# A change to a kernel

A Trainium2 kernel in raw Bass. Each change is traced through the code before it is run; then its result is given, and at the end why.

## The inputs

The reference program's inputs, by name, type and shape:

~~~text
x: float32 [1, 128, 256]
ctx_768: float32 [1, 12544, 192]
L0_xattn_Wq: float32 [256, 256]
L0_xattn_bq: float32 [256]
L0_xattn_Wk: float32 [192, 256]
L0_xattn_bk: float32 [256]
L0_xattn_Wv: float32 [192, 256]
L0_xattn_bv: float32 [256]
L0_xattn_W1: float32 [256, 512]
L0_xattn_b1: float32 [512]
L0_xattn_W2: float32 [512, 256]
L0_xattn_b2: float32 [256]
L0_attn_c_attn_w: float32 [256, 768]
L0_attn_c_attn_b: float32 [768]
L0_attn_c_proj_w: float32 [256, 256]
L0_attn_c_proj_b: float32 [256]
L0_ffn_Wg: float32 [256, 8]
L0_ffn_bg: float32 [8]
L0_ffn_W1: float32 [8, 256, 1024]
L0_ffn_b1: float32 [8, 1024]
L0_ffn_W2: float32 [8, 1024, 256]
L0_ffn_b2: float32 [8, 256]
L1_xattn_Wq: float32 [256, 1024]
L1_xattn_Wk: float32 [192, 1024]
L1_xattn_Wv: float32 [192, 1024]
L1_xattn_Wo: float32 [1024, 256]
L1_xattn_bo: float32 [256]
L1_attn_W: float32 [256, 256]
L1_ffn_router_kernel_DE: float32 [256, 8]
L1_ffn_kernel_gating_EDF: float32 [8, 256, 512]
L1_ffn_kernel_up_EDF: float32 [8, 256, 512]
L1_ffn_kernel_down_EFD: float32 [8, 512, 256]
~~~

## The kernel

This version passes the check below. Parts that the changes do not touch are left out, as marked.

~~~python
from contextlib import ExitStack
import numpy as np
import concourse.bass as bass
from concourse import mybir
F32 = mybir.dt.float32
F16 = mybir.dt.float16
ALU = mybir.AluOpType
ACT = mybir.ActivationFunctionType
AX = mybir.AxisListType
P = 128
EPS = 1e-5
H = 16
VS = 32.0
EXP_SHIFT = 8 * 0.6931471805599453
VS16 = float(np.array([VS, VS], np.float16).view(np.float32)[0])
class Settle:
    def __init__(self, engine, sem):
        self.engine, self.sem, self.n = engine, sem, 0
    def __call__(self, ins):
        self.n += 1
        ins.then_inc(self.sem, 1)
        self.engine.wait_ge(self.sem, self.n)
def bc(ap, axis, shape):
    return ap.unsqueeze(axis).to_broadcast(shape)
def by_rows(region, a, n):
    return region[:, 0:a * n].rearrange("p (a n) -> p a n", a=a)
def perceiver_kernel(nc, d, out):
    _, N_TOK, D = d["x"].shape
    _, M, C = d["ctx_768"].shape
    NE = d["L0_ffn_Wg"].shape[1]
# ... lines 31 to 33 left out
    NT = M // P
    CH = 7
    NCH = NT // CH
    assert NT % CH == 0
    CW = CH * C
    MAXC = 448
    MAXB = 2
    CLEN = CH * P
    assert CLEN == MAXB * MAXC
    CB = C - P
    NF, NF1 = F0 // P, F1 // P
    with ExitStack() as ctx:
        def sb(name, shape, dt):
            return ctx.enter_context(nc.sbuf_tensor(name, shape, dt))
        def sem(name):
            return ctx.enter_context(nc.semaphore(name))
# ... lines 50 to 52 left out
        q_all = sb("q_all", [P, 5, H * P], F16)
        q_max, q_one, q_two = (q_all[:, n, :] for n in range(3))
        spare = q_all[:, 3:5, :].rearrange("p a b -> p (a b)")
        scratch = q_all[:, :, :].rearrange("p a b -> p (a b)").bitcast(F32)
# ... lines 57 to 66 left out
        v16 = sb("v16", [P, 2 * 8 * 130], F16)
        cp = wv16[:, 0:2, :].rearrange("p a n -> p (a n)").bitcast(F32).rearrange("p (k n) -> p k n", k=4)
        W = sb("W", [P, 15680], F32)
# ... lines 70 to 73 left out
        att = sb("att", [P, 1024], F32)
# ... lines 75 to 81 left out
        small = sb("small", [P, 400], F32)
        minus_half = sb("minus_half", [P, 1], F32)
        ps = ctx.enter_context(nc.psum_tensor("ps", [P, 8, 512], F32))
# ... lines 85 to 88 left out
        def dram(name, shape, dt=F16):
            return nc.dram_tensor(name, shape, dt, kind="Internal").ap()
        ld_x, ld_bias, ld_w, ld_w2, st_out = (sem(n) for n in ("ld_x", "ld_bias", "ld_w", "ld_w2", "st_out"))
        ld_exp0 = [sem(f"ld_exp0_{e}") for e in range(NE)]
# ... lines 93 to 98 left out
        st_hi, st_low = ([sem(f"st_{part}{n}") for n in range(3)] for part in ("hi", "low"))
        POOL_SPLITS = 4
        COLS_IN, TAIL_IN, GATE_IN = 6 * 16, 13 * 16, 15 * 16
        EARLY = 40
        PROJ_IN = (16, 4 * 16)
        WV_IN = (2 * 16, 4 * 16)
        REST_IN = (3 * 16, 4 * 16)
        dve_own, pool_own = sem("dve_own"), sem("pool_own")
        bk_made = sem("bk_made")
        constants, rows_blank, keys_const = sem("constants"), sem("rows_blank"), sem("keys_const")
# ... lines 109 to 121 left out
        values_summed, values_hi, values_hi_act, values_made = (
            sem(n) for n in ("values_summed", "values_hi", "values_hi_act", "values_made"))
        values0_summed, values0_out = sem("values0_summed"), sem("values0_out")
        sums_read = sem("sums_read")
        scored, exped, low_made, weighed, att_made = (
            sem(n) for n in ("scored", "exped", "low_made", "weighed", "att_made"))
        wo_turned, wo_in, att_parts = sem("wo_turned"), sem("wo_in"), sem("att_parts")
        low_placed = sem("low_placed")
        outT_made, outT_turned = sem("outT_made"), sem("outT_turned")
        tail_blank, cp_blank = sem("tail_blank"), sem("cp_blank")
        sa_centred, sa_exped, sa_turned, sa_copied = (
            sem(n) for n in ("sa_centred", "sa_exped", "sa_turned", "sa_copied"))
        step_pe, step_act, step_dve = sem("step_pe"), sem("step_act"), sem("step_dve")
        gate_in, gate_exped, gate_made, gate_pr = (sem(n) for n in ("gate_in", "gate_exped", "gate_made", "gate_pr"))
        x_made = sem("x_made")
        hid_summed, hid_made, hid_act, exp_summed, exp_added = (
            sem(n) for n in ("hid_summed", "hid_made", "hid_act", "exp_summed", "exp_added"))
        CL, row = {}, 0
        for name, n in (("L0_xattn_bq", 2), ("L0_xattn_bk", 2), ("L0_xattn_bv", 2), ("L0_xattn_b1", 4),
                        ("L0_attn_c_attn_b", 4), ("L0_ffn_b1", NE * F0 // P)):
            CL[name] = row
            row += n
        BR = {name: n for n, name in enumerate(("L0_xattn_b2", "L0_attn_c_attn_b", "L0_attn_c_proj_b",
                                                "L1_xattn_bo", "L0_ffn_bg"))}
        def col(name, i):
            return cols[:, CL[name] + i:CL[name] + i + 1]
        def row_select(name):
            return ident[0:8, BR[name]:BR[name] + 1].to_broadcast([8, P])
        class XA:
            pass
        L0, L1 = XA(), XA()
# ... lines 153 to 184 left out
        SECOND_SHIFT = 8
        L0.gw, L1.gw = 256, 512
        L1.vw, L1.per_bank = 2 * L1.dh + 2, 3
        QUERIES = (1, 2)
        W1_OFF, W2_OFF, CA_OFF = 7616, 8640, 9664
        FIRST = 4
        def half_of(t):
            return int(t >= FIRST)
        def wview(off, a, b):
            return W[:, off:off + a * b].rearrange("p (a b) -> p a b", a=a)
        def v_tile(n):
            w = 8 * L1.vw
            return v16[:, n % 2 * w:(n % 2 + 1) * w].rearrange("p (h c) -> p h c", h=8)
# ... lines 198 to 204 left out
        def heads_of(L, u):
            h = u // (L.hp // 2) * L.hp + u % (L.hp // 2)
            return h, h + L.apart
# ... lines 208 to 225 left out
        def turns_of1():
            turns = [("keys", 0, 0)]
            for b in range(L1.nB):
                if b + 1 < L1.nB:
                    turns.append(("keys", b + 1, 0))
                c, i = L1.blocks[b]
                turns += [("max", c, j) for j in heads_of(L1, i)]
            return turns
        TURNS = (turns_of0(), turns_of1())
        def pairs_of(L):
            pairs, before, last = [], [], {}
            for i, (kind, n, h) in enumerate(TURNS[L.n]):
                if L is L0:
                    pair = i % 4
                else:
                    pair = n % 2 if kind == "keys" else 2 + h % 2
                pairs.append(pair)
                before.append(last.get(pair))
                last[pair] = i
            return pairs, before
        (PAIR0, BEFORE0), (PAIR1, BEFORE1) = pairs_of(L0), pairs_of(L1)
        PAIR, BEFORE = (PAIR0, PAIR1), (BEFORE0, BEFORE1)
        def is_direct(L, h):
            return h // L.apart % 2 == 1
        def among(L, h):
            return h // (2 * L.apart) * L.apart + h % L.apart
        def by_kind(L, t):
            t = t.rearrange("p (a j k) -> p a j k", j=2, k=L.apart)
            return t[:, :, 0, :], t[:, :, 1, :]
        N_RED, N_COP, N_MRG, PREV = {}, {}, {}, {}
# ... lines 256 to 266 left out
        def n_max(L, c, h):
            place = 2 * (h % L.hp % L.apart if L is L0 else 0) + h // L.apart % 2
            return L.n * NCH * H + L.place[c, h // L.hp] * L.hp + place + 1
        def k_part(L, b, part):
            return L.k_parts[2 * ((L.k0 + b) % 3) + part]
        def part_stores(L, c, g=0):
            last = L.k0 + L.place[c, (g + 1) * (L.nI // L.ng) - 1]
            return [16 * ((last - n) // 3 + 1) for n in range(3)]
# ... lines 275 to 294 left out
        VPARTS = ((0, 2), (2, 4), (4, 6), (6, CH))
# ... lines 296 to 302 left out
        def s_bank(i):
            return ps[:, i % 3, :]
        def v_bank(i):
            return ps[:, 3 + i % 2, 0:L1.gw]
        def n_scored1(g, t, j):
            return 2 * NT + (g * NT + t) * 2 + j + 1
        def out_cols(h):
            o = (h % L1.per_bank) * L1.vw
            return ps[:, O1_BANK + h // L1.per_bank, o:o + L1.vw]
        def p_split(part, b, j):
            o = (2 * part + b) * 1024 + j * 512
            return p16_flat[:, o:o + 512]
# ... lines 315 to 318 left out
        EXPERT0 = 2 * (E0_STAGE, E0_VALUES, E0_KEYS, E0_PROBS)
        halves = [t[:, n * (M // 2):(n + 1) * (M // 2)].bitcast(F32) for n in range(2) for t in (ctxT_a_hi, ctxT_a_lo, ctxT_b)]
        EXPERT1 = [r[:, 0:3072] for r in halves] + [W[:, 0:3072], W[:, 3072:6144]]
        wa, wr = by_rows(W[:, 14336:14848], 2, D), by_rows(W[:, 14848:14864], 2, NE)
        sa_attT = scratch[:, 0:2 * P].rearrange("p (a q) -> p a q", a=2)
        ff_hT = scratch[:, 256:256 + 4 * P].rearrange("p (a q) -> p a q", a=4)
        q_half = scratch[:, 0:512].rearrange("p (j a q) -> p j a q", j=2, a=2)
        kT = scratch[:, 512:768].rearrange("p (a q) -> p a q", a=2)
        sa_prob = scratch[:, 768:768 + 2048].rearrange("p (s q) -> p s q", s=H)
        sa_probT = scratch[:, 2816:2816 + 2048].rearrange("p (s q) -> p s q", s=H)
        v_tok = att[:, 512:512 + D + 16]
        per_sum, sa_out = scratch[:, 0:512], scratch[:, 512:1024]
        def sa_slot(h):
            return h % 8 // 2 * 4 + h // 8 * 2 + h % 2
        wT = scratch[0:8, 4480:4480 + P]
        hT2 = [scratch[:, 1024 * n:1024 * (n + 1)].rearrange("p (f q) -> p f q", f=NF) for n in range(2)]
        attT1 = scratch[:, 0:1024].rearrange("p (a q) -> p a q", a=8)
        prob, mask = scratch[:, 0:128], scratch[:, 128:256]
        probT, va_rows = scratch[:, 256:384], scratch[0:1, 384:768]
        fuse = [scratch[:, 1024 * n:1024 * n + NF1 * P].rearrange("p (f q) -> p f q", f=NF1) for n in range(2)]
        sig = [scratch[:, 1024 * n + 512:1024 * n + 512 + NF1 * P] for n in range(2)]
        g_pr, g_w = small[:, 240:248], small[:, 248:256]
        PE_AT, PE_HID, PE_FFN, PE_Q, PE_K, PE_V, PE_SC, PE_SUM, PE_AV, PE_PR = range(1, 11)
        PE_WT, PE_B2, PE_WO, PE_VS, PE_VT, PE_VY = range(11, 17)
        A_K, A_VTOK, A_WT, A_VEXP, A_VT = range(1, 6)
        D_AT, D_HID, D_Q, D_PT, D_ATT, D_VCEN, D_VROWS = range(1, 8)
        def sync(sp):
            def load_blocks(s, region, src):
                a, n = src.shape[0] // P, src.shape[1]
                sp.dma_start(by_rows(region, a, n), src.rearrange("(a p) n -> p a n", p=P)).then_inc(s, 16)
            def load_split(s, region, src):
                n = src.shape[1]
                sp.dma_start(region[:, 0:n], src[0:P, :]).then_inc(s, 16)
                sp.dma_start(region[0:CB, n:2 * n], src[P:C, :]).then_inc(s, 16)
            ctx_dram = d["ctx_768"][0].rearrange("(p t) c -> p (t c)", p=P)
            def load_chunk(c):
                if c >= 3:
                    sp.wait_ge(ctx_hi_cast, c - 2)
                    sp.wait_ge(ctx_split, c - 2)
                sp.dma_start(ctx32[c % 3], ctx_dram[:, c * CW:(c + 1) * CW]).then_inc(ld_ctx[c % 3], 16)
            def store_keys(L, b):
                c, i = L.blocks[b]
                n = L.k0 + b
                rows, ks = slice(i * P, (i + 1) * P), slice(c * CLEN, (c + 1) * CLEN)
                sp.wait_ge(keys_hi, n + 1)
                sp.dma_start(L.dram[0][rows, ks], k_part(L, b, 0)).then_inc(st_hi[n % 3], 16)
                sp.wait_ge(keys_low, n + 1)
                sp.dma_start(L.dram[1][rows, ks], k_part(L, b, 1)).then_inc(st_low[n % 3], 16)
            def wait_stores(L, c, g=0):
                for n, value in enumerate(part_stores(L, c, g)):
                    sp.wait_ge(st_hi[n], value)
                    sp.wait_ge(st_low[n], value)
            def load_keys0(c):
                wait_stores(L0, c)
                if c >= 2:
                    sp.wait_ge(scored, 2 * (c - 1) * CH)
                for r, part in enumerate((0, 1, 0)):
                    src = L0.dram[part][:, c * CLEN:(c + 1) * CLEN].rearrange("(s p) k -> p s k", p=32)
                    sp.dma_start(KW0[c % 2][32 * r:32 * (r + 1), :, :], src).then_inc(ld_keys[c % 2], 16)
            def store_values(c):
                for u, own in enumerate((slice(0, 4 * VT0), slice(4 * VT0, VROW))):
                    sp.wait_ge(values0_out, 4 * c + 2 * u + 2)
                    sp.dma_start(values_dram[c, :, own], v_out[:, own]).then_inc(st_val[u], 16)
            def load_values0(c):
                for u in range(2):
                    sp.wait_ge(st_val[u], 16 * (c + 1))
                if c >= 2:
                    sp.wait_ge(weighed, (c - 1) * CH)
                sp.dma_start(v_in[c % 2], values_dram[c]).then_inc(ld_val[c % 2], 16)
# ... lines 388 to 445 left out
            for i in range(4):
                sp.dma_start(cp[32 * i:32 * i + 16, :, :], proj[i]).then_inc(ld_cp, 16)
            def load_expert0(e):
                load_blocks(ld_exp0[e], EXPERT0[e][0], d["L0_ffn_W1"][e])
                load_blocks(ld_exp0[e], EXPERT0[e][1], d["L0_ffn_W2"][e])
            for c in range(2, NCH):
                load_keys0(c)
                load_values0(c)
            sp.wait_ge(scored, 2 * NT)
            load_expert0(0)
            load_expert0(2)
            sp.wait_ge(weighed, NT)
            load_expert0(1)
            load_expert0(3)
            for e in range(4):
                sp.wait_ge(exp_summed, e + 1)
                load_expert0(e + 4)
            sp.wait_ge(exp_summed, 5)
            load_blocks(ld_w, L1.wq, d["L1_xattn_Wq"])
            load_split(ld_w, L1.wk, d["L1_xattn_Wk"])
            sp.wait_ge(q_projected, 3)
            sp.wait_ge(wk_made, 2)
            load_split(ld_wv, L1.wv, d["L1_xattn_Wv"])
            load_blocks(ld_w2, L1.wo, d["L1_xattn_Wo"])
            def load_part1(e, n):
                name = ("L1_ffn_kernel_gating_EDF", "L1_ffn_kernel_up_EDF", "L1_ffn_kernel_down_EFD")[n]
                load_blocks(ld_exp1[e], EXPERT1[e][:, 1024 * n:1024 * (n + 1)], d[name][e])
            def load_expert1(e):
                for n in range(3):
                    load_part1(e, n)
            for b in range(L1.nB):
                store_keys(L1, b)
# ... lines 478 to 504 left out
        def gpsimd(pool):
            settle = Settle(pool, pool_own)
            def rsqrt_var(k):
                rstd = small[:, 8:9]
                pool.wait_ge(ln_var, k + 1)
                pool.tensor_tensor(rstd, rstd, minus_half[:, :], ALU.pow).then_inc(ln_rstd, 1)
            def split_weights16(w, dst, n, low=None):
                top, rest = w[:, 0:n], w[0:CB, n:2 * n]
                settle(pool.tensor_scalar(top, top, VS, None, ALU.mult))
                settle(pool.tensor_copy(dst[:, 0, :], top))
                settle(pool.tensor_tensor(dst[:, 1, :], top, dst[:, 0, :], ALU.subtract))
                settle(pool.tensor_scalar(rest, rest, VS, None, ALU.mult))
                settle(pool.tensor_copy(dst[0:CB, 2, :], rest))
                settle(pool.tensor_tensor(dst[0:CB, 3, :], rest, dst[0:CB, 2, :], ALU.subtract))
                ins = pool.tensor_copy(dst[CB:P, 2, :], rest)
                if low is not None:
                    ins = pool.tensor_copy(low, dst[0:CB, 3, :])
                return ins
# ... lines 523 to 546 left out
            bk = CL["L0_xattn_bk"]
            pool.tensor_scalar(bk_scaled, cols[:, bk:bk + 2], VS, None, ALU.mult).then_inc(bk_made, 1)
            pool.wait_ge(bk_made, 1)
            for g in range(2):
# ... lines 551 to 588 left out
            rsqrt_var(2)
            pool.wait_ge(step_pe, PE_B2)
            pool.memset(q_two[CB:P, :].bitcast(F32), 0.0).then_inc(rows_blank, 1)
            pool.wait_ge(rows_blank, 2)
# ... lines 593 to 626 left out
        def tensor(pe):
            def mm(out_, lhsT, rhs, start, stop, **kw):
                return pe.matmul(out_, lhsT, rhs, start=start, stop=stop, **kw)
            def turn_xn(k, bank):
                pe.wait_ge(ln_xn, k + 1)
                pe.transpose(ps[:, bank, 0:P], xn[:, 0:P], ident[:, :])
                pe.transpose(ps[:, bank, P:2 * P], xn[:, P:2 * P], ident[:, :]).then_inc(ln_turned, 1)
            def project_q(L):
                wq = by_rows(L.wq, 2, L.inner)
                pe.wait_ge(ld_w, PROJ_IN[L.n])
                pe.wait_ge(ln_made, 1 if L is L0 else 4)
                for i in range(L.nI):
                    o = ps[:, 7, i * P:(i + 1) * P] if L is L0 else ps[:, 6 + i // 4, i % 4 * P:(i % 4 + 1) * P]
                    for a in range(2):
                        ins = mm(o, wq[:, a, i * P:(i + 1) * P], xnT[:, a, :], a == 0, a == 1)
                    if L is L0 or i == L.nI - 1:
                        ins.then_inc(q_projected, 1)
            def turn_ab(c, slot):
                c16 = ctx16[c % 4]
                hi, b = (ps[:, 2 * slot + n, :].bitcast(F16) for n in range(2))
                pe.wait_ge(ctx_split, c + 1)
                for t in range(CH):
                    pe.transpose(hi[:, t * P:(t + 1) * P], c16[:, t, 0:P], ident16[:, :])
                for t in range(CH):
                    s = slice(t * P, (t + 1) * P)
                    k = half_of(t)
                    pe.transpose(b[k * CB:(k + 1) * CB, s], c16[:, t, P:C], ident16[:, :])
                    ins = pe.transpose(b[(1 - k) * CB:(2 - k) * CB, s], c16[:, t, C + P:2 * C], ident16[:, :])
                ins.then_inc(ab_turned, 1)
            def turn_lo(c, slot):
                lo = ps[:, 2 * slot, :].bitcast(F16)
                for t in range(CH):
                    ins = pe.transpose(lo[:, t * P:(t + 1) * P], ctx16[c % 4][:, t, C:C + P], ident16[:, :])
                ins.then_inc(lo_turned, 1)
# ... lines 661 to 681 left out
            def value_products(o, k, wv_low, vs):
                ks = slice(k * P, (k + 1) * P)
                mm(o, ctxT_a_hi[:, ks], wv16[:, 0, vs], True, False)
                mm(o, ctxT_a_hi[:, ks], wv16[:, 1, vs], False, False)
                mm(o, ctxT_a_lo[:, ks], wv16[:, 0, vs], False, False)
                mm(o, ctxT_b[:, ks], wv16[:, 2, vs], False, False)
                return mm(o, ctxT_b[:, ks], wv_low[half_of(k % CH)][:, vs], False, True)
            def values0(c, u, slot):
                pe.wait_ge(wv_made, 1)
                a, b = VPARTS[u]
                for t in range(a, b):
                    k = c * CH + t
                    ins = value_products(ps[:, 2 * slot, (t - a) * L0.gw:(t - a + 1) * L0.gw], k, L0.wv_low,
                                         slice(0, L0.gw))
                ins.then_inc(values0_summed, 1)
            def score_pair(L, c, h, slots):
                b = L.place[c, h // L.hp]
                pe.wait_ge(keys_hi, L.k0 + b + 1)
                for n in range(MAXB):
                    for j in range(2):
                        rows, hj = slice(64 * j, 64 * (j + 1)), h + j * L.apart
                        ins = mm(ps[:, 2 * slots[j] + n, 0:MAXC], q_max[rows, hj * P:(hj + 1) * P],
                                 k_part(L, b, 0)[rows, n * MAXC:(n + 1) * MAXC], True, True)
                        if n == MAXB - 1:
                            ins.then_inc(max_scored, 1)
# ... lines 707 to 815 left out
            def attend1():
# ... lines 817 to 820 left out
                for g in range(2):
                    for t in range(NT + 1):
                        if t < NT:
# ... lines 824 to 833 left out
                            if i == FIRST:
                                pe.wait_ge(low_placed, 1)
                            value_products(v_bank(i), t, L1.wv_low, slice(g * L1.gw, (g + 1) * L1.gw)).then_inc(values_summed, 1)
                            if g == 0 and t == 0:
                                pe.wait_ge(q_placed, 2)
# ... lines 839 to 861 left out
            def add_causal(r):
                mm(ps[:, 4 + r, :], ident[:, :], bc(causal[:, :], 1, [P, 4, P]), True, False, skip_group_check=True)
# ... lines 864 to 928 left out
            def hidden0(e):
                b = e % 2
                w1 = by_rows(EXPERT0[e][0], 2, F0)
                pe.wait_ge(ld_exp0[e], 32)
                if e >= 2:
                    pe.wait_ge(hid_made, 2 * (e - 1))
                for k in range(NF // 4):
                    for j in range(4):
                        f = 4 * k + j
                        for a in range(2):
                            ins = mm(ps[:, 2 + 2 * b + k, j * P:(j + 1) * P], w1[:, a, f * P:(f + 1) * P], xnT[:, a, :],
                                     a == 0, a == 1)
                    ins.then_inc(hid_summed, 1)
            def down0(e):
                b = e % 2
                w2 = by_rows(EXPERT0[e][1], NF, D)
                pe.wait_ge(hid_made, 2 * (e + 1))
                if e >= 2:
                    pe.wait_ge(exp_added, e - 1)
                for f in range(NF):
                    ins = mm(ps[:, 6 + b, 0:D], hT2[b][:, f, :], w2[:, f, :], f == 0, f == NF - 1)
                ins.then_inc(exp_summed, 1)
            for e in range(NE + 1):
                if e < NE:
                    hidden0(e)
                if e == 0:
                    pe.wait_ge(gate_made, 1)
                    pe.transpose(ps[0:8, 0, 0:P], g_w, ident[:, :]).then_inc(step_pe, 1)
                if e == 1:
                    pe.wait_ge(step_act, A_WT)
                    mm(ps[:, 1, 0:D], wT, bias2, True, True).then_inc(step_pe, 1)
                if e:
                    down0(e - 1)
            turn_xn(3, 6)
            project_q(L1)
            attend1()
# ... lines 965 to 977 left out
            for a in range(4, 8):
                if a in (4, 7):
                    pe.wait_ge(wo_in, 2 if a == 4 else 3)
                ins = mm(ps[:, 4, 0:D], attT1[:, a, :], wo[:, a, :], False, a == 7)
            ins.then_inc(step_pe, 1)
# ... lines 983 to 1002 left out
            def hidden1(e):
                b = e % 2
                region = EXPERT1[e]
                pe.wait_ge(ld_exp1[e], 48)
                if e >= 2:
                    pe.wait_ge(hid_made, 2 * NE + e - 1)
                for o, w in ((ps[:, 2 + 2 * b, :], by_rows(region[:, 0:1024], 2, F1)),
                             (ps[:, 3 + 2 * b, :], by_rows(region[:, 1024:2048], 2, F1))):
                    for f in range(NF1):
                        for a in range(2):
                            ins = mm(o[:, f * P:(f + 1) * P], w[:, a, f * P:(f + 1) * P], xnT[:, a, :], a == 0, a == 1)
                    ins.then_inc(hid_summed, 1)
            def down1(e):
                b = e % 2
                wdn = by_rows(EXPERT1[e][:, 2048:3072], NF1, D)
                pe.wait_ge(hid_made, 2 * NE + e + 1)
                if e >= 2:
                    pe.wait_ge(exp_added, NE + e - 1)
                for f in range(NF1):
                    ins = mm(ps[:, 6 + b, 0:D], fuse[b][:, f, :], wdn[:, f, :], f == 0, f == NF1 - 1)
                ins.then_inc(exp_summed, 1)
            for e in range(NE + 1):
                if e < NE:
# ... lines 1026 to 1028 left out
        def scalar(act):
            def exp(out_, in_, scale=1.0):
                return act.activation(out_, in_, ACT.Exp, scale=scale)
            def copy_xnT(k, bank):
                act.wait_ge(ln_turned, k + 1)
                act.copy(xnT[:, :, :], ps[:, bank, 0:2 * P].rearrange("p (a b) -> p a b", a=2)).then_inc(ln_made, 1)
            def cast_chunk(c):
                act.wait_ge(ld_ctx[c % 3], 16 * (c // 3 + 1))
                if c >= 4:
                    act.wait_ge(lo_turned, c - 3)
                act.copy(ctx16[c % 4][:, :, 0:C],
                         ctx32[c % 3].rearrange("p (t c) -> p t c", t=CH)).then_inc(ctx_hi_cast, 1)
# ... lines 1041 to 1054 left out
            def copy_maxima(L, c, h, slot):
                banks = 2 if L is L0 else 3
                src = ps[:, 2 * slot:2 * slot + banks, 0:MAXC]
                act.wait_ge(max_scored, n_max(L, c, h if L is L0 else h + 1))
                if m := N_MRG.get((L.n, c, h)):
                    if m > 3:
                        act.wait_ge(max_merged, m - 3)
                    dst = L.copied[m % 3]
                else:
                    dst = L.running[:, among(L, h), :]
                act.copy(dst.rearrange("p (n k) -> p n k", n=banks), src).then_inc(max_copied, 1)
            def values0_copy(c, u, slot):
                a, b = VPARTS[u]
                src = ps[:, 2 * slot, :].rearrange("p (h c) -> p h c", c=L0.dh)
                dst = v_out[:, a * VT0:b * VT0].rearrange("p (h c) -> p h c", c=VW0)
                act.wait_ge(values0_summed, 4 * c + u + 1)
                if c:
                    act.wait_ge(st_val[u // 2], 16 * c)
                act.copy(dst[:, :, 0:L0.dh], src[:, 0:(b - a) * H, :]).then_inc(values0_out, 1)
            def first_pass(L):
                for i, (kind, n, h) in enumerate(TURNS[L.n]):
                    if kind == "ab":
# ... lines 1077 to 1079 left out
                        act.copy(ctxT_a_hi[:, n * CLEN:(n + 1) * CLEN],
                                 ps[:, i % 4 * 2, :].bitcast(F16)[:, 0:CLEN]).then_inc(hi_out, 1)
                    elif kind == "keys":
                        if L is L0 and n == 0:
# ... lines 1084 to 1091 left out
            def load_exp_table():
                exp(small[:, 10:11], minus_half[:, :])
            def attend0():
                first_pass(L0)
                load_exp_table()
                for t in range(NT):
                    for j in range(2):
                        n = 2 * t + j
                        act.wait_ge(scored, n + 1)
                        if t >= 2:
                            act.wait_ge(weighed, t - 1)
                        exp(p_whole[t % 2][:, j * 1024:(j + 1) * 1024].rearrange("p (b k) -> p b k", b=2),
                            ps[:, n % 3 * 2:n % 3 * 2 + 2, :], 1.0 / VS).then_inc(exped, 1)
# ... lines 1105 to 1126 left out
            def gate(k, second):
                act.wait_ge(gate_pr, 1 if k == 0 else 2)
                exp(g_pr, g_pr).then_inc(gate_exped, 1)
                if second:
                    act.wait_ge(gate_pr, 3)
                    exp(g_pr, g_pr).then_inc(gate_exped, 1)
# ... lines 1133 to 1136 left out
            copy_xnT(1, 0)
            act.wait_ge(step_pe, PE_K)
            for a in range(2):
                ins = act.activation(kT[:, a, :], ps[:, 3, a * P:(a + 1) * P], ACT.Identity,
                                     bias=col("L0_attn_c_attn_b", 2 + a))
            ins.then_inc(step_act, 1)
            act.wait_ge(step_pe, PE_V)
            act.copy(v_tok[:, 0:D], ps[:, 2, 0:D]).then_inc(step_act, 1)
            for r in range(4):
                act.wait_ge(sa_centred, r + 1)
                own = sa_prob[:, 4 * r:4 * (r + 1), :]
                exp(own, own).then_inc(sa_exped, 1)
                if r:
                    act.wait_ge(sa_turned, r)
                    act.copy(sa_probT[:, 4 * (r - 1):4 * r, :].rearrange("p n q -> p (n q)"), ps[:, r - 1, :]).then_inc(sa_copied, 1)
            copy_xnT(2, 0)
            gate(0, False)
            def gelu0(e):
                b = e % 2
                for k in range(NF // 4):
                    act.wait_ge(hid_summed, 2 * e + k + 1)
                    if e >= 2:
                        act.wait_ge(exp_summed, e - 1)
                    for j in range(4):
                        f = 4 * k + j
                        ins = act.activation(hT2[b][:, f, :], ps[:, 2 + 2 * b + k, j * P:(j + 1) * P],
                                             ACT.Gelu_apprx_tanh, bias=col("L0_ffn_b1", e * NF + f))
                    ins.then_inc(hid_made, 1)
            for e in range(NE):
                gelu0(e)
                if e == 0:
                    act.wait_ge(step_pe, PE_WT)
                    act.copy(wT, ps[0:8, 0, 0:P]).then_inc(step_act, 1)
            act.wait_ge(ld_w, PROJ_IN[1])
            act.wait_ge(rows_blank, 2)
            wk_b = L1.wk[0:CB, 1024:2048]
            act.activation(L1.wk16[:, 0, :], L1.wk[:, 0:1024], ACT.Copy, scale=VS)
            act.activation(L1.wk16[0:CB, 2, :], wk_b, ACT.Copy, scale=VS)
            act.activation(L1.wk16[CB:P, 2, :], wk_b, ACT.Copy, scale=VS).then_inc(wk_scaled, 1)
            copy_xnT(3, 6)
            act.wait_ge(q_projected, 3)
            act.wait_ge(rows_blank, 3)
            by_head = q_max.rearrange("p (b i j q) -> p b i j q", b=2, i=4, j=2)
            q4 = ps[:, 6:8, :].rearrange("p b (i q) -> p b i q", i=4)
            for j in range(2):
                rows = slice(64 * j, 64 * (j + 1))
                act.activation(by_head[rows, :, :, j, :], q4[rows], ACT.Copy, scale=0.125).then_inc(q_hi, 1)
            attend1()
            for n, (a, b, bank) in enumerate(((0, 4, 3), (4, 7, 0), (7, 8, 1))):
# ... lines 1186 to 1195 left out
            for e in range(NE):
                b = e % 2
                act.wait_ge(hid_summed, 2 * NE + 2 * e + 1)
                if e >= 2:
                    act.wait_ge(hid_made, 2 * NE + e - 1)
                act.activation(sig[b], ps[:, 2 + 2 * b, :], ACT.Silu).then_inc(hid_act, 1)
        def vector(dve):
            settle = Settle(dve, dve_own)
            def ts(out_, a, s1, s2, op0, op1=None):
                if op1 is None:
                    return dve.tensor_scalar(out_, a, s1, None, op0)
                return dve.tensor_scalar(out_, a, s1, s2, op0, op1)
            def tt(out_, a, b, op):
                return dve.tensor_tensor(out_, a, b, op)
            def layernorm(k):
                stats, mv, rstd = small[:, 0:6], small[:, 6:8], small[:, 8:9]
                settle(dve.bn_stats(stats, x[:, :]))
                settle(dve.bn_aggr(mv, stats))
                ts(rstd, mv[:, 1:2], EPS, None, ALU.add).then_inc(ln_var, 1)
                dve.wait_ge(ln_rstd, k + 1)
                ts(xn[:, :], x[:, :], mv[:, 0:1], rstd, ALU.subtract, ALU.mult).then_inc(ln_xn, 1)
            def residual(bank, value, n):
                dve.wait_ge(step_pe, value)
                tt(x[:, :], ps[:, bank, 0:D], x[:, :], ALU.add).then_inc(x_made, 1)
                dve.wait_ge(x_made, n)
            def split_chunk(c):
                whole = ctx32[c % 3].rearrange("p (t c) -> p t c", t=CH)
                dve.wait_ge(ld_ctx[c % 3], 16 * (c // 3 + 1))
                dve.wait_ge(ctx_hi_cast, c + 1)
                tt(ctx16[c % 4][:, :, C:2 * C], whole, ctx16[c % 4][:, :, 0:C], ALU.subtract).then_inc(ctx_split, 1)
            def keys_low_out(L, b, slot):
                n = L.k0 + b
# ... lines 1228 to 1239 left out
            def merge(L, c, h):
                m = N_MRG[L.n, c, h]
                dve.wait_ge(max_copied, N_COP[L.n, c, h])
                if before := N_MRG.get((L.n, PREV[L.n, c, h], h)):
                    dve.wait_ge(max_merged, before)
                own = L.running[:, among(L, h), :]
                tt(own, own, L.copied[m % 3], ALU.max).then_inc(max_merged, 1)
            def first_pass(L):
                turns, first_maxima = TURNS[L.n], maxima1(0)
                for i in range(len(turns) + 2):
                    kind, n, h = turns[i] if i < len(turns) else ("end", 0, 0)
                    if kind == "ab":
# ... lines 1252 to 1254 left out
                        dve.tensor_copy(ctxT_b[:, n * CLEN:(n + 1) * CLEN],
                                        ps[:, i % 4 * 2 + 1, :].bitcast(F16)[:, 0:CLEN]).then_inc(b_out, 1)
                    elif kind == "lo":
                        dve.wait_ge(lo_turned, n + 1)
                        dve.tensor_copy(ctxT_a_lo[:, n * CLEN:(n + 1) * CLEN],
                                        ps[:, i % 4 * 2, :].bitcast(F16)[:, 0:CLEN]).then_inc(lo_out, 1)
                        if n == 0:
                            place_q0()
# ... lines 1263 to 1281 left out
                if L is L0:
# ... lines 1283 to 1295 left out
                    dve.tensor_copy(shift_pair[:, 0:H], shift_hi)
                    tt(shift_pair[:, H:2 * H], mx_all, shift_hi, ALU.subtract).then_inc(shift_made, 1)
                    rows = L.shift_rows
                    dve.wait_ge(shift_turned, 1)
# ... lines 1300 to 1305 left out
            def maxima1(g):
# ... lines 1307 to 1330 left out
                dve.tensor_copy(shift_pair[:, own], hi16)
                tt(shift_pair[:, H + 8 * g:H + 8 * (g + 1)], mx, hi16, ALU.subtract).then_inc(shift_made, 1)
            def add_shifts(g, bank):
                rows, heads = L1.shift_rows, slice(8 * g, 8 * (g + 1))
                dve.wait_ge(shift_turned, 2 + g)
                dve.wait_ge(rows_blank, 3)
                tt(q_two[rows, g * 1024:(g + 1) * 1024].rearrange("p (h q) -> p h q", h=8),
                   bc(ps[rows, bank, 0:P], 1, [32, 8, P]), bc(by16[rows, heads], 2, [32, 8, P]),
                   ALU.mult).then_inc(rows_made, 1)
            def place_q0():
                dve.wait_ge(q_projected, 2)
                dve.wait_ge(cols_made, 1)
                for g in range(2):
                    settle(ts(qT[:, g, :], ps[:, 7, g * P:(g + 1) * P], col("L0_xattn_bq", g), 0.25, ALU.add, ALU.mult))
                    settle(dve.tensor_copy(q_part[:, g, :], qT[:, g, :]))
                    tt(q_rest[:, g, :], qT[:, g, :], q_part[:, g, :], ALU.subtract)
                    tt(q_max[:, g * 1024:(g + 1) * 1024].rearrange("p (h q) -> p h q", h=8),
                       bc(q_part[:, g, :], 1, [P, 8, P]), bc(head16[:, :], 2, [P, 8, P]), ALU.mult).then_inc(q_hi, 1)
            def split_values1(i):
                v4 = v_tile(i)
                vp = v_bank(i).rearrange("p (h c) -> p h c", h=8)
                if i % 2 == 0:
                    dve.wait_ge(values_summed, i + 1)
                    if i >= 2:
                        dve.wait_ge(weighed, NT + i - 1)
                    dve.tensor_copy(v4[:, :, 0:L1.dh], vp).then_inc(values_hi, 1)
                    dve.wait_ge(values_hi, i // 2 + 1)
                else:
                    dve.wait_ge(values_hi_act, i // 2 + 1)
                tt(v4[:, :, L1.dh + 2:L1.vw], vp, v4[:, :, 0:L1.dh], ALU.subtract).then_inc(values_made, 1)
            def normalise0():
                dve.wait_ge(weighed, NT)
                dve.tensor_copy(att[:, 512:1024], ps[:, O0_BANK, :]).then_inc(outT_made, 1)
                dve.wait_ge(outT_turned, 1)
                o = ps[:, T0_BANK, :].rearrange("p (h c) -> p h c", h=H)
                inv = small[:, 16:32]
                settle(ts(inv, o[:, :, L0.dh], VS, None, ALU.mult))
                settle(dve.reciprocal(inv, inv))
                tt(att[:, 0:D].rearrange("p (h c) -> p h c", h=H), o[:, :, 0:L0.dh], bc(inv, 2, [P, H, L0.dh]),
                   ALU.mult).then_inc(att_made, 1)
# ... lines 1371 to 1387 left out
            def divide1():
                inv = small[:, 224:232]
                dve.wait_ge(sums_read, 3)
                settle(dve.reciprocal(inv, inv))
                a = att[:, 0:L1.gw].rearrange("p (h c) -> p h c", h=8)
                tt(a, a, bc(inv, 2, [P, 8, L1.dh]), ALU.mult).then_inc(att_made, 1)
                dve.wait_ge(att_made, 2)
            def attend0():
                first_pass(L0)
                dve.wait_ge(values0_out, 4 * NCH)
                dve.memset(cp, 0.0).then_inc(cp_blank, 1)
                settle(dve.tensor_reduce(quarter, head16[:, :].rearrange("p (a j) -> p j a", j=2), AX.X, ALU.add))
                ts(quarter, quarter, 0.25, None, ALU.mult)
                dve.memset(ones32, 1.0)
                normalise0()
            def attend1():
                first_pass(L1)
                second_maxima = maxima1(1)
                for g in range(2):
                    for t in range(NT):
# ... lines 1408 to 1411 left out
                        for j in range(2):
                            dve.wait_ge(exped, n_scored1(g, t, j))
                            tt(p_split(1, t % 2, j), s_bank(2 * i + j), p_split(0, t % 2, j),
                               ALU.subtract).then_inc(low_made, 1)
                            next(second_maxima, None)
                        if i == NT + 3:
                            divide1()
                    normalise1(g)
            def gate(k, bank, second):
                mxe, tot, rank = small[:, 256:257], small[:, 257:258], small[:, 264:272]
                grid, eq = small[:, 272:336], small[:, 336:400]
                g3, q3 = (t.rearrange("p (e j) -> p e j", e=NE) for t in (grid, eq))
                logits = ps[:, bank, 0:NE]
                dve.wait_ge(gate_in, k + 1)
                settle(dve.tensor_reduce(mxe, logits, AX.X, ALU.max))
                ts(g_pr, logits, mxe, None, ALU.subtract).then_inc(gate_pr, 1)
                dve.wait_ge(gate_exped, k + 1)
                settle(dve.tensor_reduce(tot, g_pr, AX.X, ALU.add))
                settle(dve.reciprocal(tot, tot))
                settle(ts(g_pr, g_pr, tot, None, ALU.mult))
                pj, pe_ = bc(g_pr, 1, [P, NE, NE]), bc(g_pr, 2, [P, NE, NE])
                tt(g3, pj, pe_, ALU.is_gt)
                settle(tt(q3, pj, pe_, ALU.is_equal))
                settle(tt(q3, q3, lower[:, :, :], ALU.mult))
                settle(tt(g3, g3, q3, ALU.add))
                settle(dve.tensor_reduce(rank, g3, AX.X, ALU.add))
                last = ts(rank, rank, 1.5, None, ALU.is_lt)
                if second:
                    settle(dve.tensor_reduce(mxe, g_pr, AX.X, ALU.max))
                    ts(g_pr, g_pr, mxe, None, ALU.subtract).then_inc(gate_pr, 1)
                    dve.wait_ge(gate_exped, 3)
                else:
                    settle(last)
                settle(tt(g_w, g_pr, rank, ALU.mult))
                settle(dve.tensor_reduce(tot, g_w, AX.X, ALU.add))
                if not second:
                    settle(ts(tot, tot, 1e-6, None, ALU.add))
                settle(dve.reciprocal(tot, tot))
                ts(g_w, g_w, tot, None, ALU.mult).then_inc(gate_made, 1)
                dve.wait_ge(gate_made, k + 1)
            def add_expert(e, first):
                b = e % 2
                dve.wait_ge(exp_summed, first + e + 1)
                dve.scalar_tensor_tensor(out=x[:, :], in0=ps[:, 6 + b, 0:D], scalar=g_w[:, e:e + 1], in1=x[:, :],
                                         op0=ALU.mult, op1=ALU.add).then_inc(exp_added, 1)
                dve.wait_ge(exp_added, first + e + 1)
            dve.memset(col_in, 0.0).then_inc(col_blank, 1)
            dve.wait_ge(constants, 1)
            dve.tensor_copy(ident16[:, :], ident[:, :]).then_inc(ident16_made, 1)
            dve.tensor_reduce(by16[:, :], ident[:, :].rearrange("p (a h) -> p h a", h=H), AX.X, ALU.add)
            dve.wait_ge(ld_x, 16)
            layernorm(0)
            split_chunk(0)
            split_chunk(1)
            attend0()
            dve.wait_ge(step_pe, PE_AT)
            ts(sa_attT[:, 0, :], ps[:, 0, 0:P], col("L0_xattn_bv", 0), None, ALU.add)
            ts(sa_attT[:, 1, :], ps[:, 0, P:2 * P], col("L0_xattn_bv", 1), None, ALU.add).then_inc(step_dve, 1)
            dve.wait_ge(step_pe, PE_HID)
            for f in range(4):
# ... lines 1472 to 1480 left out
                             quarter[:, j:j + 1], ALU.add, ALU.mult)
            ins.then_inc(step_dve, 1)
            mx = small[:, 16:32]
            dve.wait_ge(step_pe, PE_SC)
            for r in range(4):
                scores = ps[:, 4 + r, :].rearrange("p (n q) -> p n q", n=4)
                own = mx[:, 4 * r:4 * (r + 1)]
                settle(dve.tensor_reduce(own, scores, AX.X, ALU.max))
                tt(sa_prob[:, 4 * r:4 * (r + 1), :], scores, bc(own, 2, [P, 4, P]), ALU.subtract).then_inc(sa_centred, 1)
            dve.wait_ge(sa_turned, 4)
            dve.tensor_copy(sa_probT[:, 12:16, :].rearrange("p n q -> p (n q)"), ps[:, 3, :]).then_inc(step_dve, 1)
            dve.wait_ge(step_pe, PE_SUM)
            settle(dve.reciprocal(per_sum, ps[:, 4, :]))
            dve.wait_ge(step_pe, PE_AV)
            tt(sa_out, ps[:, 5, :], per_sum, ALU.mult).then_inc(step_dve, 1)
            residual(6, PE_PR, 2)
            layernorm(2)
            gate(0, 1, False)
            residual(1, PE_B2, 3)
            for e in range(NE):
                add_expert(e, 0)
            layernorm(3)
            wk_a, wk_b = L1.wk[:, 0:1024], L1.wk[0:CB, 1024:2048]
            dve.wait_ge(ld_w, PROJ_IN[1])
            dve.wait_ge(wk_scaled, 1)
            dve.scalar_tensor_tensor(out=L1.wk16[:, 1, :], in0=wk_a, scalar=VS, in1=L1.wk16[:, 0, :],
                                     op0=ALU.mult, op1=ALU.subtract)
            for k in range(2):
                ins = dve.scalar_tensor_tensor(out=L1.wk16[k * CB:(k + 1) * CB, 3, :], in0=wk_b, scalar=VS,
                                               in1=L1.wk16[0:CB, 2, :], op0=ALU.mult, op1=ALU.subtract)
            ins.then_inc(wk_made, 1)
            dve.wait_ge(q_hi, 4)
            hi, low = (t.rearrange("p (b i j q) -> p b i j q", b=2, i=4, j=2) for t in (q_max, q_two))
            q4 = ps[:, 6:8, :].rearrange("p b (i q) -> p b i q", i=4)
            for j in range(2):
                rows = slice(64 * j, 64 * (j + 1))
                dve.scalar_tensor_tensor(out=low[0:CB, :, :, j, :], in0=q4[rows], scalar=0.125, in1=hi[rows, :, :, j, :],
                                         op0=ALU.mult, op1=ALU.subtract).then_inc(q_low, 1)
            attend1()
            wsum = small[:, 20:22]
# ... lines 1521 to 1527 left out
            settle(dve.tensor_reduce(tmx, ps[:, 1, 0:P], AX.X, ALU.max))
            ts(prob, ps[:, 1, 0:P], tmx, 1.0 / 16, ALU.subtract, ALU.mult).then_inc(step_dve, 1)
            dve.wait_ge(step_act, A_VEXP)
            settle(dve.tensor_reduce(ttot, prob, AX.X, ALU.add))
# ... lines 1532 to 1539 left out
            settle(dve.reciprocal(spr, spr))
            ts(prob, prob, spr, None, ALU.mult).then_inc(step_dve, 1)
            residual(3, PE_VY, 5)
            layernorm(5)
            gate(1, 1, True)
            for e in range(NE):
                b = e % 2
                dve.wait_ge(hid_act, e + 1)
                dve.wait_ge(hid_summed, 2 * NE + 2 * e + 2)
                if e >= 2:
                    dve.wait_ge(exp_summed, NE + e - 1)
                tt(fuse[b].rearrange("p f q -> p (f q)"), ps[:, 3 + 2 * b, :], sig[b], ALU.mult).then_inc(hid_made, 1)
                if e:
                    add_expert(e - 1, NE)
# ... lines 1554 to 1560 left out
_OUTS = [((1, 128, 256), "float32")]
def kernel(**inputs):
# ... lines 1563 to 1568 left out
    for name in inputs:
        a = _np.ascontiguousarray(inputs[name])
        arrays[f"in_{name}_dram"] = a
        args[name] = nc.dram_tensor(f"in_{name}_dram", a.shape, _mybir.dt.from_np(a.dtype), kind="ExternalInput").ap()
    shape, dtype = _OUTS[0]
    out = nc.dram_tensor("out_0_dram", shape, _mybir.dt.from_np(_np.dtype(dtype)), kind="ExternalOutput").ap()
# ... lines 1575 to 1578 left out
~~~

## The check

Each version is built for the chip and then run in the instruction-level simulator with its race detector on. The run must end, and the outputs must be finite and agree with the reference within bounds. A version can fail by a data race, a semaphore race, a deadlock, NaN or inf, wrong values, a read of memory that it has not written, or a refusal by the build. The simulator fills memory that was never written with NaN and refuses most reads of bytes that still belong to an earlier tile.

## Change 1, to the kernel above

~~~diff
--- before.py
+++ after.py
@@ -134,6 +134,7 @@
         step_pe, step_act, step_dve = sem("step_pe"), sem("step_act"), sem("step_dve")
         gate_in, gate_exped, gate_made, gate_pr = (sem(n) for n in ("gate_in", "gate_exped", "gate_made", "gate_pr"))
         x_made = sem("x_made")
+        w2_cast, w2_split, h_split = (sem(n) for n in ("w2_cast", "w2_split", "h_split"))
         hid_summed, hid_made, hid_act, exp_summed, exp_added = (
             sem(n) for n in ("hid_summed", "hid_made", "hid_act", "exp_summed", "exp_added"))
         CL, row = {}, 0
@@ -331,6 +332,12 @@
         def sa_slot(h):
             return h % 8 // 2 * 4 + h // 8 * 2 + h % 2
         wT = scratch[0:8, 4480:4480 + P]
+        WS = 32.0
+        w2_parts = [[W[:, o:o + 1024].bitcast(F16).rearrange("p (f n) -> p f n", f=NF) for o in homes]
+                    for homes in ((7616, 8640), (9664, 6144))]
+        h_parts = [[scratch[:, o:o + 512].bitcast(F16).rearrange("p (f q) -> p f q", f=NF)
+                    for o in (2048 + 1024 * n, 2560 + 1024 * n)] for n in range(2)]
+        g_s = small[:, 224:232]
         hT2 = [scratch[:, 1024 * n:1024 * (n + 1)].rearrange("p (f q) -> p f q", f=NF) for n in range(2)]
         attT1 = scratch[:, 0:1024].rearrange("p (a q) -> p a q", a=8)
         prob, mask = scratch[:, 0:128], scratch[:, 128:256]
@@ -458,8 +465,10 @@
             load_expert0(1)
             load_expert0(3)
             for e in range(4):
-                sp.wait_ge(exp_summed, e + 1)
-                load_expert0(e + 4)
+                sp.wait_ge(hid_summed, 2 * (e + 1))
+                load_blocks(ld_exp0[e + 4], EXPERT0[e + 4][0], d["L0_ffn_W1"][e + 4])
+                sp.wait_ge(w2_split, e + 1)
+                load_blocks(ld_exp0[e + 4], EXPERT0[e + 4][1], d["L0_ffn_W2"][e + 4])
             sp.wait_ge(exp_summed, 5)
             load_blocks(ld_w, L1.wq, d["L1_xattn_Wq"])
             load_split(ld_w, L1.wk, d["L1_xattn_Wk"])
@@ -941,12 +950,17 @@
                     ins.then_inc(hid_summed, 1)
             def down0(e):
                 b = e % 2
-                w2 = by_rows(EXPERT0[e][1], NF, D)
-                pe.wait_ge(hid_made, 2 * (e + 1))
+                (hi, low), (w_hi, w_low) = h_parts[b], w2_parts[b]
+                o = ps[:, 6 + b, 0:D]
+                pe.wait_ge(w2_split, e + 1)
                 if e >= 2:
                     pe.wait_ge(exp_added, e - 1)
                 for f in range(NF):
-                    ins = mm(ps[:, 6 + b, 0:D], hT2[b][:, f, :], w2[:, f, :], f == 0, f == NF - 1)
+                    if f % 4 == 0:
+                        pe.wait_ge(h_split, 2 * e + f // 4 + 1)
+                    mm(o, hi[:, f, :], w_hi[:, f, :], f == 0, False)
+                    mm(o, hi[:, f, :], w_low[:, f, :], False, False)
+                    ins = mm(o, low[:, f, :], w_hi[:, f, :], False, f == NF - 1)
                 ins.then_inc(exp_summed, 1)
             for e in range(NE + 1):
                 if e < NE:
@@ -1149,6 +1163,13 @@
                 if r:
                     act.wait_ge(sa_turned, r)
                     act.copy(sa_probT[:, 4 * (r - 1):4 * r, :].rearrange("p n q -> p (n q)"), ps[:, r - 1, :]).then_inc(sa_copied, 1)
+            def cast_w2(e):
+                act.wait_ge(ld_exp0[e], 32)
+                if e >= 2:
+                    act.wait_ge(exp_summed, e - 1)
+                act.activation(w2_parts[e % 2][0], by_rows(EXPERT0[e][1], NF, D), ACT.Copy, scale=WS).then_inc(w2_cast, 1)
+            cast_w2(0)
+            cast_w2(1)
             copy_xnT(2, 0)
             gate(0, False)
             def gelu0(e):
@@ -1156,7 +1177,7 @@
                 for k in range(NF // 4):
                     act.wait_ge(hid_summed, 2 * e + k + 1)
                     if e >= 2:
-                        act.wait_ge(exp_summed, e - 1)
+                        act.wait_ge(h_split, 2 * (e - 2) + k + 1)
                     for j in range(4):
                         f = 4 * k + j
                         ins = act.activation(hT2[b][:, f, :], ps[:, 2 + 2 * b + k, j * P:(j + 1) * P],
@@ -1167,6 +1188,8 @@
                 if e == 0:
                     act.wait_ge(step_pe, PE_WT)
                     act.copy(wT, ps[0:8, 0, 0:P]).then_inc(step_act, 1)
+                elif e + 1 < NE:
+                    cast_w2(e + 1)
             act.wait_ge(ld_w, PROJ_IN[1])
             act.wait_ge(rows_blank, 2)
             wk_b = L1.wk[0:CB, 1024:2048]
@@ -1451,8 +1474,9 @@
                 dve.wait_ge(gate_made, k + 1)
             def add_expert(e, first):
                 b = e % 2
+                g = g_w if first else g_s
                 dve.wait_ge(exp_summed, first + e + 1)
-                dve.scalar_tensor_tensor(out=x[:, :], in0=ps[:, 6 + b, 0:D], scalar=g_w[:, e:e + 1], in1=x[:, :],
+                dve.scalar_tensor_tensor(out=x[:, :], in0=ps[:, 6 + b, 0:D], scalar=g[:, e:e + 1], in1=x[:, :],
                                          op0=ALU.mult, op1=ALU.add).then_inc(exp_added, 1)
                 dve.wait_ge(exp_added, first + e + 1)
             dve.memset(col_in, 0.0).then_inc(col_blank, 1)
@@ -1493,12 +1517,34 @@
             settle(dve.reciprocal(per_sum, ps[:, 4, :]))
             dve.wait_ge(step_pe, PE_AV)
             tt(sa_out, ps[:, 5, :], per_sum, ALU.mult).then_inc(step_dve, 1)
+            def split_w2(e):
+                hi, low = w2_parts[e % 2]
+                dve.wait_ge(w2_cast, e + 1)
+                dve.scalar_tensor_tensor(out=low, in0=by_rows(EXPERT0[e][1], NF, D), scalar=WS, in1=hi, op0=ALU.mult,
+                                         op1=ALU.subtract).then_inc(w2_split, 1)
+            def split_hidden(e, k):
+                own = slice(4 * k, 4 * (k + 1))
+                hi, low = (t[:, own, :] for t in h_parts[e % 2])
+                dve.wait_ge(hid_made, 2 * e + k + 1)
+                if e >= 2:
+                    dve.wait_ge(exp_summed, e - 1)
+                settle(dve.tensor_copy(hi, hT2[e % 2][:, own, :]))
+                tt(low, hT2[e % 2][:, own, :], hi, ALU.subtract).then_inc(h_split, 1)
+            split_w2(0)
             residual(6, PE_PR, 2)
             layernorm(2)
             gate(0, 1, False)
-            residual(1, PE_B2, 3)
+            ts(g_s, g_w, 1.0 / WS, None, ALU.mult)
             for e in range(NE):
-                add_expert(e, 0)
+                for k in range(2):
+                    split_hidden(e, k)
+                if e + 1 < NE:
+                    split_w2(e + 1)
+                if e == 1:
+                    residual(1, PE_B2, 3)
+                if e:
+                    add_expert(e - 1, 0)
+            add_expert(NE - 1, 0)
             layernorm(3)
             wk_a, wk_b = L1.wk[:, 0:1024], L1.wk[0:CB, 1024:2048]
             dve.wait_ge(ld_w, PROJ_IN[1])
~~~

### Trace

1. Hunks in order.
 - New semaphores w2_cast, w2_split and h_split.
 - New views: `w2_parts` in W at 7616, 8640, 9664 and 6144 (1024 fp32 words each), `h_parts` in scratch words 2048-4095, and `g_s = small[:, 224:232]`.
 - Sync: expert e+4 loads W1 after `hid_summed >= 2(e+1)` and W2 after `w2_split >= e+1`.
 - PE: `down0` becomes three fp16 products per f into bank 6+b.
 - ACT: `cast_w2`, and `gelu0` now waits on h_split.
 - DVE: `split_w2`, `split_hidden`, `g_s`, a moved `residual(1, PE_B2, 3)`, and `add_expert` one trip late.

2. Shapes. hT2 is [P, NF, P] over 1024 words, so NF = 8. D = 256, so W2 is 8*256 = 2048 elements, and 1024 fp32 words hold 2048 fp16 values. An h part is 512 words = 1024 fp16 = 8*128. The matmul takes fp16 with fp16 on both sides, K = 128, N = 256. These operands are legal. A flat view is bitcast and then rearranged, as elsewhere in the code.

3. Scratch overlap. hT2 uses words 0-2047. h_parts b=0 is 2048-2559 and 2560-3071; b=1 is 3072-3583 and 3584-4095. wT is 4480-4607, clear of both. sa_prob is 768-2815 and sa_probT is 2816-4863. Does the first split_hidden write beat their readers? It waits hid_made 1. Gelu(0) follows hidden0(0), which needs xnT from layernorm(2), which follows residual(6, PE_PR). PE_PR completes after PE_AV, the reader of sa_probT, in PE order. Closed for the self-attention data.

4. scratch is q_all bitcast: 5*2048 fp16 = 5120 words. q_two is fp16 columns 4096-6143, so words 2048-3071. This is exactly h_parts[0]. The pool does `pool.wait_ge(step_pe, PE_B2)` then `pool.memset(q_two[CB:P, :].bitcast(F32), 0.0).then_inc(rows_blank, 1)`. P=128 and C is greater than P, so CB = C-P; with ctx_768 halves stacked at k*CB, CB is 64. The memset writes partitions 64-127, words 2048-3071. PE_B2 is step_pe value 12, raised at e == 1 in the PE loop, by the bias2 matmul, before down0(0). Formerly hT2 occupied only words 0-2047, so q_two was free in the FFN. Now h_parts[0] hi and low of expert 0 live there.

5. Order of that memset against the new accesses. DVE split_hidden(0, 0) waits `hid_made` 1 and writes words 2048-2303 and 2560-2815 on all partitions. The PE reads them in down0(0) after `h_split` 1. The pool's waits near this point are rsqrt_var(2) and step_pe 12, then the memset. The PE emits step_pe 12 after hidden0(1) and after `step_act, A_WT`. ACT raises A_WT after gelu0(0). Nothing makes the pool wait for exp_summed or h_split. DVE split_hidden(0, 1) may run at the same time as the memset, and down0(0) reads the bytes right after the bias2 matmul. For experts 2, 4 and 6 the same words are written again, with waits on exp_summed only; no DVE or PE wait on rows_blank precedes them in the printed lines. The pool lines after the memset (593 onward) are left out, but they come later on that queue and cannot delay it.

6. Could another edge order it? The DVE waits in the loop are hid_made, exp_summed, w2_cast, `step_pe, PE_B2` in residual at e == 1, exp_added, x_made and dve_own. PE_B2 says the PE matmul ended, not the memset. ACT's `act.wait_ge(rows_blank, 2)` comes after all gelus. So the pool write and the PE reads of partitions 64-127 are unordered: a race on every schedule under a detector. If the memset lands between split and read, hidden values for expert 0 become zero as well.

7. W homes. 7616, 8640 and 9664 match W1_OFF, W2_OFF and CA_OFF; 6144-7167 lies past EXPERT1's W[:, 0:6144]. cast_w2(0) writes 7616 before copy_xnT(2, 0); ACT has passed `sa_turned` 3, which follows the QKV work. If 7616 holds the latent W1, it was read in the PE_HID step, earlier in PE order. cast_w2(1) writes 9664-10687, the self-attention c_attn weights, whose last printed reader raises PE_V, and ACT waited PE_V. split_w2(0) writes 8640, formerly W2, read by PE_FFN. The left-out lines hide the exact extents, the 6144 home among them, so this stays probable only.

8. Deadlock test. DVE at e=0: split_hidden(0, 0) and (0, 1) need hid_made 1 and 2, from gelu0(0). split_w2(1) needs w2_cast 2, done early. At e=1: hid_made 4, then split_w2(2) needs w2_cast 3, which ACT issues after gelu0(1) behind `exp_summed >= 1`. down0(0) needs w2_split 1 and h_split 1 and 2, all present. Then residual and add_expert(0). At e=2: PE hidden0(2) needs hid_made 2, present; gelu0(2) needs h_split 1; split_hidden(2) needs exp_summed 1; cast_w2(3) needs exp_summed 2, from down0(1), with h_split 4 and w2_split 2. down0(2) needs exp_added 1. No cycle. At the last trip, down0(7) needs w2_split 8 and exp_added 6, both available.

9. Sync reload. W1 of e+4 follows hid_summed 2(e+1), the last reader of W1(e). W2 of e+4 follows w2_split e+1, which followed cast e; both readers are done. ld_exp0[e] reaching 32 means both loads landed. Closed.

10. `low` is overwritten by split_w2(e+1) at parity (e+1)%2 while down0(e-1) reads it: DVE waited w2_cast e+2, whose cast waited exp_summed e. Ordered. g_s is written once by `ts` with no settle and read two trips later, after DVE settles and waits. small 224-231 is later `inv` of divide1, written after use. The scale is right: WS cancels with 1/WS, and bias2 is added through residual with no scale.

11. Weighing. The count logic and the arithmetic hold. The standing fault is the pool's memset of `q_two[CB:P, :]`, words 2048-3071 of scratch, against h_parts[0], with only `step_pe, PE_B2` in front of it and down0(0) behind it. It needs no unseen line. The wrong values it could cause would be met only after the detector. A data race is the forecast.

Verdict before the run: it fails with a data race (chance of passing: 5 in 100).

### Result

The version failed with a data race.

~~~text
RaceCondition: Single-core race (core 0)
WRITE(q_all) without proper synchronization with prior op READ(q_all) which is DVE instruction #363, but this WRITE is only synchronized with DVE instructions through #360.
Prior Instruction I-22860 : DVE TensorTensor wait:S[dve_own]>=39 out=[dt.float16@q_all_set+5120:[[10240, 128], [1, 512]]] in=[dt.float32@q_all_set:[[5120, 128], [1, 512]], dt.float16@q_all_set+4096:[[10240, 128], [1, 512]]] op=AluOpType.subtract  update:S[h_split]++1
Current Instruction I-1514 :  PL Memset wait:S[step_pe]>=12 out=[dt.float32@q_all_set+329728:[[5120, 64], [1, 1024]]] mode=Const constant=0  update:S[rows_blank]++1
~~~

## Trying a fix

Steps 4 to 6 found this. DVE #363 is `split_hidden(0, 0)` reading `hi` at word 2048; the memset starts at 329728 = 64*5120 + 2048 behind only `step_pe` 12. It must follow the last `h_parts` reader, so the pool should also await `exp_summed` 8.

~~~diff
--- before.py
+++ after.py
@@ -598,4 +598,5 @@
             rsqrt_var(2)
             pool.wait_ge(step_pe, PE_B2)
+            pool.wait_ge(exp_summed, NE)
             pool.memset(q_two[CB:P, :].bitcast(F32), 0.0).then_inc(rows_blank, 1)
             pool.wait_ge(rows_blank, 2)
~~~

`exp_summed` 7 already covers `h_parts[0]`. Count 8 also covers `h_parts[1]`, which `L1.wk16` likely overlaps in `spare`; ACT writes it behind `rows_blank` 2. No printed expert-loop wait needs the later pool work, so a deadlock is unlikely. The left-out pool lines and the extents of the W homes remain the main risk of a second race. Chance of passing: 77 in 100.

The patched version passed the check.

The run confirms that the added wait closes the reported race, with no deadlock or second fault; the patched version was not run on a chip. "must follow the last `h_parts` reader" is too wide: the blanked words hold only `h_parts[0]`, for which `exp_summed` 7 suffices. Count 8 guards a guessed `L1.wk16` home and gives up overlap of the memset, and of ACT's `wk16` writes, with `down0(7)`. If that guess is right, letting ACT's `wk16` writes overlap `down0(7)` would itself be a race. No run tested count 7.

## Why change 1 failed

The rule that conflicting accesses on two engines need a semaphore between them is in the Trainium skill's "Trainium Architecture — The Big Picture": engines run in parallel, and unsynchronised access to the same memory is a real hazard. Before the change `hT2` ended at word 2047, so `q_two` was free by `PE_B2`. A chip is exposed: the memset can zero parts of hi and low before `down0(0)` reads them (not run).

The trace in hindsight. The forecast was right. Steps 4 to 6 decided it. Step 5 stressed the PE reads and `split_hidden(0, 1)`; the reported pair is the memset against the read in `split_hidden(0, 0)`, the same missing edge.

Three slips, none of which touches the verdict. Step 5 says that the later writes come "with waits on exp_summed only"; `split_hidden` also waits on `hid_made`, though neither is a wait on Pool. Step 7 names a "last printed reader" of the c_attn weights, but no PE line that reads them is printed. Step 10 says, loosely, that `g_s` is "read two trips later". Its first read is `add_expert(0)` in trip e == 1, one trip after the first; the ordering conclusion stands.

Step 7 left the W homes open because lines are missing. The patched version keeps those homes and also keeps both `h_parts` in `scratch`, so the check found no fault there once the memset waited; for the chip this settles nothing. Step 8's counts recount.

To carry over. When new buffers are carved from an aliased region such as `scratch`, convert every other view of it (`q_two` here) to the same words, and check that every conflicting access through those views, an early blanking included, is ordered against the new ones.
